# A change to a kernel

A Trainium2 kernel in Tile. Each change is traced through the code before it is run; then its result is given, and at the end why.

## The inputs

From the reference program:

~~~python
kernel_name = 'mk_seq_postln_d2_jaxref_r8_07a1cf'
~~~

The reference program's inputs, by name, type and shape:

~~~text
L0_attn_x: float32 [2, 1024, 128]
L0_attn_mask: bool [256, 256]
L0_attn_Wq: float32 [128, 128]
L0_attn_Wk: float32 [128, 128]
L0_attn_Wv: float32 [128, 128]
L0_attn_Wout: float32 [128, 128]
L0_ffn_wqkv: float32 [2, 128, 1536]
L0_ffn_q_scale: float32 [2, 64]
L0_ffn_k_scale: float32 [2, 64]
L0_ffn_wo: float32 [2, 512, 128]
L0_ffn_ln_g: float32 [2, 128]
L0_ffn_ln_b: float32 [2, 128]
L0_ffn_w1: float32 [2, 128, 682]
L0_ffn_b1: float32 [2, 682]
L0_ffn_w2: float32 [2, 341, 128]
L0_ffn_b2: float32 [2, 128]
L1_attn_Wq: float32 [2, 128, 128]
L1_attn_Wk: float32 [128, 128]
L1_attn_Wv: float32 [128, 128]
L1_attn_Wo: float32 [128, 256]
L1_ffn_gate_w: float32 [128, 8]
L1_ffn_fc_w: float32 [8, 128, 512]
L1_ffn_proj_w: float32 [8, 512, 128]
~~~

## The kernel

This version passes the check below. Parts that the changes do not touch are left out, as marked.

~~~python
from contextlib import ExitStack
import concourse.bass as bass
import concourse.tile as tile
from concourse import mybir
from concourse._compat import with_exitstack
F32 = mybir.dt.float32
AF = mybir.ActivationFunctionType
ALU = mybir.AluOpType
AX = mybir.AxisListType
P = 128
B = 2
T = 1024
D = 128
NBLK = 2
NT = 4
# ... lines 16 to 20 left out
C_TRI, C_ONES, C_REG, C_LE, C_CAP, C_J, C_DEST, C_DUMP = (
    777, 905, 1033, 1041, 1105, 1121, 1143, 1175,
)
E = 8
REGION = 32
# ... lines 26 to 34 stand in the diff
def transformer_kernel(ctx: ExitStack, tc: tile.TileContext, a, out):
    nc = tc.nc
    blocks = [(b, hf) for hf in range(NBLK) for b in range(B)]
    cp = ctx.enter_context(tc.tile_pool(name="const", bufs=1))
    xp = ctx.enter_context(tc.tile_pool(name="x", bufs=3))
    sp = ctx.enter_context(tc.tile_pool(name="small", bufs=3))
    cst = cp.tile([P, C_ALL], F32, name="cst")
    nc.sync.dma_start(cst[:, :C_BAND], a["cst"][:, :C_BAND])
    x = {}
    for b, hf in blocks:
        x[b, hf] = xp.tile([P, NT, D], F32, tag=f"x{b}{hf}", name=f"x0_{b}{hf}")
    for hf in range(NBLK):
# ... lines 47 to 50 left out
    for n, w in enumerate(("Wq", "Wk", "Wv", "Wout")):
        nc.scalar.dma_start(wa[:, n, :], a[w])
    for hf in range(NBLK):
# ... lines 54 to 58 left out
    shift = cst[:, C_SH : C_SH + P]
    carry = cst[:, C_CARRY : C_CARRY + P]
# ... lines 61 to 67 left out
    def transpose_tiles(ps, src, n):
        for i in range(n):
            nc.tensor.transpose(ps[:, i * P : (i + 1) * P], src(i), ident)
    def norm_factors(y, n):
        st = sp.tile([P, n, 6], F32, tag="ln_st", name="ln_st")
        mv = sp.tile([P, n, 2], F32, tag="ln_mv", name="ln_mv")
        rs = sp.tile([P, n], F32, tag="ln_rs", name="ln_rs")
        for i in range(n):
            nc.vector.bn_stats(st[:, i, :], y[:, i, :])
        for i in range(n):
            nc.vector.bn_aggr(mv[:, i, :], st[:, i, :])
        nc.gpsimd.tensor_scalar_add(rs, mv[:, :, 1], EPS)
        nc.gpsimd.tensor_tensor(rs, rs, neghalf.to_broadcast([P, n]), ALU.pow)
        return mv, rs
    def norm_apply(o, y, factors, n):
        mv, rs = factors
        for i in range(n):
            nc.vector.tensor_scalar(
                o[:, i, :], y[:, i, :], mv[:, i, 0:1], rs[:, i : i + 1], ALU.subtract, ALU.mult
            )
    def layernorm(o, y, n):
        norm_apply(o, y, norm_factors(y, n), n)
    AHEAD = 7
    def first_attention(pool, pool2, psm, loads):
        def ring(name):
            return psm.tile([P, 512], F32, tag="ring", bufs=7, name=name)
# ... lines 94 to 97 left out
        for n in range(3):
            kt = pool.tile([P, T], F32, name=f"kTb{n}")
# ... lines 100 to 113 left out
        def prepare_x(b, hf):
# ... lines 115 to 122 left out
            part = xTs[b][:, hf * 512 : (hf + 1) * 512]
            (nc.vector.tensor_copy if hf else nc.scalar.copy)(part, ps)
        def project(b, hf, n):
            ps = ring("ps_qk")
            part = slice(hf * 512, (hf + 1) * 512)
# ... lines 128 to 132 left out
        def spread(u):
            b, g = divmod(u, 4)
            qa, qb = (qms[(2 * u + hf) % 4] for hf in range(2))
            for h in range(4):
                rows, to = slice(32 * g + 8 * h, 32 * g + 8 * h + 8), slice(32 * h, 32 * h + 8)
                nc.sync.dma_start(qa[to, :], alls[b][0][rows, :512])
                nc.sync.dma_start(kts[u % 3][to, :], alls[b][1][rows, :])
            for h in range(4):
                rows, to = slice(32 * g + 8 * h, 32 * g + 8 * h + 8), slice(32 * h, 32 * h + 8)
# ... lines 142 to 158 left out
        def max_score(m, h, j):
# ... lines 160 to 162 left out
            qt, kh, head = h // 4, h // 2 % 2, h % 2 + 2 * j
# ... lines 164 to 170 left out
            return lambda: nc.vector.reduce_max(mx[:, head, qt, kh : kh + 1], s, axis=AX.X)
        def max_row(m):
            nm = pool2.tile([P, 16], F32, tag="nm", name=f"nm{m}")
            nc.vector.tensor_reduce(
                nm, mxs.pop(m).rearrange("p h t k -> p (h t) k"), AX.X, ALU.max, negate=True
            )
            nms[m] = nm
        def max_shift(m):
            ps = ring("ps_nm")
            nc.tensor.transpose(ps[:16, :P], nms.pop(m), ident)
            row = pool2.tile([16, P], F32, tag="row", name=f"row{m}")
            nc.vector.tensor_copy(row, ps[:16, :P])
            nc.sync.dma_start(
                heads(qs[m])[:, 8:9, :].rearrange("h r (t c) -> h r t c", c=P), row
            )
# ... lines 186 to 192 stand in the diff
            nc.tensor.matmul(
                s, k[32 * head : 32 * head + 32, kt * P : (kt + 1) * P],
                q[32 * head : 32 * head + 32, :], start=True, stop=True,
            )
            pr = prs[m, kt]
            return lambda: nc.scalar.activation(pr[:, head, :], s, AF.Exp)
        def values(m, kt):
            b, g = divmod(m // 2, 4)
            if kt == 0:
                accs[m] = acc_tile("av")
            pr = prs.pop((m, kt))
            for h in range(4):
                nc.tensor.matmul(
                    accs[m][32 * h : 32 * h + 32, :], vps[b][:, kt, 4 * g + h, :], pr[:, h, :],
                    start=(kt == 0), stop=(kt == 7),
# ... lines 208 to 228 left out
        def finish_z(b, hf):
# ... lines 230 to 233 left out
            part = zTs[b][:, hf * 512 : (hf + 1) * 512]
            (nc.vector.tensor_copy if hf else nc.scalar.copy)(part, ps)
        def finish_out(b, hf):
# ... lines 237 to 248 left out
            xn = xp.tile([P, NT, D], F32, tag=f"x{b}{hf}", name=f"x1_{b}{hf}")
# ... lines 250 to 252 left out
        def at(step, f, *args):
            also.setdefault(step, []).append((f, args))
# ... lines 255 to 260 left out
        for hf in range(2):
# ... lines 262 to 270 left out
        for i, load in enumerate(loads):
# ... lines 272 to 275 left out
        for hf in range(2):
# ... lines 277 to 288 left out
        while i < len(stream) or due or also:
            t = stream[i][0] if i < len(stream) else 10 ** 6
            for group in (4, 3):
                part = stream[i : i + group]
# ... lines 293 to 296 left out
            while due and due[0][0] <= t:
                _, m, kt = due.pop(0)
                values(m, kt)
                if i >= len(stream) and kt == 7:
                    break
            last = due[0][0] if due else 10 ** 6
            for step in sorted(also):
                if step <= min(t, last):
                    for f, args in also.pop(step):
                        f(*args)
    HID = 341
    CH = [(0, 128), (128, 128), (256, 85)]
    def load_local(pool, layer, dma):
        w = {}
        for name, shape in (
# ... lines 312 to 318 stand in the diff
            dma(w["sc"][:, 0, n, :], row.to_broadcast([P, 64]))
            dma(w["sc"][:, 1, n, 0:32], row[:, 32:64].to_broadcast([P, 32]))
            dma(w["sc"][:, 1, n, 32:64], row[:, 0:32].to_broadcast([P, 32]))
        dma(w["wo"], a["wo"][layer].rearrange("(c p) d -> p c d", p=P))
        dma(w["w1"], a["w1"][layer])
        for c, (c0, m) in enumerate(CH):
            dma(w["w2"][:m, c, :], a["w2"][layer, c0 : c0 + m, :])
            for n in range(2):
                dma(
                    w["b1"][:m, n, c : c + 1],
                    a["b1"][layer, n * HID + c0 : n * HID + c0 + m].unsqueeze(1),
                )
        dma(w["b2"], a["b2"][layer : layer + 1, :].to_broadcast([P, D]))
# ... lines 332 to 337 stand in the diff
        def single(name):
            return psl.tile([P, 512], F32, tag="s", bufs=2, name=name)
        x_in = dict(x)
        tabls = []
        for layer in range(2):
            tabl = tab if layer else pool.tile([P, 8, 2, 2, 64], F32, name="tabl0")
            nc.gpsimd.tensor_mul(
                tabl.rearrange("p t a b d -> p t (a b d)"),
                tab.rearrange("p t a b d -> p t (a b d)"),
                ws[layer]["sc"].rearrange("p a b d -> p (a b d)").unsqueeze(1).to_broadcast([P, 8, 256]),
            )
            tabls.append(tabl)
        VB = 5
        vbufs, vhbufs = [], []
        for n in range(VB):
            v = pool.tile([P, 8, 65], F32, name=f"vb{n}")
            nc.gpsimd.memset(v[:, :, 64:65], 1.0)
            vbufs.append(v)
        for n in range(VB):
            vhbufs.append(pool.tile([P, 8, 65], F32, name=f"vh{n}"))
        N = 32
        tiles = [(layer, b, t) for layer in range(2) for t in range(8) for b in range(B)]
        hTs, x1s, lasts, st = {}, {}, {}, [{} for _ in range(N)]
        def head(layer, b, hf):
            xb = x[b, hf]
            hT = pool2.tile([P, 513], F32, tag="hT", name="hT", bufs=4)
            ps = single("ps_hT")
            transpose_tiles(ps, lambda i: xb[:, i, :], NT)
            nc.scalar.copy(hT[0:64, 0:512], ps[0:64, :])
            nc.vector.tensor_copy(hT[64:128, 1:513], ps[64:128, :])
            if hf == 0:
                nc.gpsimd.memset(hT[64:128, 0:1], 0.0)
            else:
# ... lines 371 to 442 stand in the diff
            s["hT"] = hTs[layer, b, t // NT][:, t % NT * P : (t % NT + 1) * P]
            ps = double("ps_qk2")
            for k in (1, 0):
                nc.tensor.matmul(
                    ps[:, k * 512 : (k + 1) * 512], s["hT"], w["wqkv"][:, k * 512 : (k + 1) * 512],
# ... lines 448 to 487 left out
        def factors(n):
# ... lines 489 to 543 left out
        def exps(n, ks):
            s = st[n]
            for k in ks:
                head = 2 * (k % 4) + k // 4
                nc.scalar.activation(
                    s["pm"][:, k, :], s["pm"][:, k, :], AF.Exp,
                    scale=s["rn"][:, head : head + 1], bias=s["nb"][:, k : k + 1],
# ... lines 551 to 569 left out
        def divide(n):
# ... lines 571 to 574 left out
            rs = sp.tile([P, 2, 4], F32, tag="rs", name="rs", bufs=4)
# ... lines 576 to 596 left out
        def add_x(n):
            layer, b, t = tiles[n]
            nc.vector.tensor_add(
                x1s[layer, b, t // NT][:, t % NT, :], st[n].pop("wo_ps")[:, :D],
                x_at[layer, b, t // NT][:, t % NT, :],
            )
        x_at = {(0, b, hf): x[b, hf] for b in range(B) for hf in range(NBLK)}
        early, turns, late = {}, {}, {}
        def at(when, step, f, *args):
            when.setdefault(step, []).append((f, args))
        def do(when, step):
            for f, args in when.pop(step, ()):
                f(*args)
        def next_head(layer, b, hf):
# ... lines 611 to 617 stand in the diff
                    at(late, last + 6, ff_shift, *block)
                    at(early, last + 7, ff_norm, *block)
                    at(late, last + 7, ff_turn, *block)
                    for c in range(3):
                        at(late, last + 8, ff_in, *block, c)
                    at(late, last + 9, ff_out, *block)
                    at(early, last + 10, ff_add, *block)
                    if layer == 0:
                        at(turns, last + 10, next_head, 1, b, hf)
                    else:
                        at(early, last + 10, last_norm, b, hf)
        for hf in range(NBLK):
            for b in range(B):
                head(0, b, hf)
# ... lines 632 to 638 stand in the diff
            run(scale_k, step - 1)
            run(add_x, step - 6)
            do(early, step)
            run(transpose_qk, step - 2)
            run(transpose_p, step - 4)
            do(turns, step)
# ... lines 645 to 650 left out
            run(outputs, step - 4)
            run(divide, step - 4)
            run(squares, step)
            run(project_v, step)
            run(keep_v, step)
# ... lines 656 to 662 stand in the diff
        vs = {b: pool.tile([P, 8, D], F32, name=f"vc{b}") for b in range(B)}
        xTs, ys, st = {}, {}, [{} for _ in range(N)]
        def head(b, hf):
            ps = single("ps_xTc")
            transpose_tiles(ps, lambda i: x[b, hf][:, i, :], NT)
            xTs[b, hf] = pool2.tile([P, 512], F32, tag="xTc", name="xTc", bufs=4)
            nc.scalar.copy(xTs[b, hf], ps)
            ys[b, hf] = pool2.tile([P, NT, D], F32, tag="yc", name=f"yc{b}{hf}", bufs=4)
        def project(n):
            b, t = tiles[n]
            hf, i = divmod(t, NT)
            ps = st[n]["ps"] = single("ps_qkv")
            nc.tensor.matmul(
                ps, xTs[b, hf][:, i * P : (i + 1) * P], wc, start=True, stop=True
# ... lines 677 to 716 left out
        def exps(n):
# ... lines 718 to 720 left out
            s["pc"] = pool2.tile([P, 2, T], F32, tag="pc", name="pc", bufs=2)
            s["sums"] = pool2.tile([P, 2], F32, tag="sumc", name="sumc", bufs=6)
            nmx = pool2.tile([P, 2], F32, tag="nmxc", name="nmxc", bufs=2)
            for k, ps in enumerate(s.pop("sc")):
                nc.vector.tensor_add(ps[:, n_k - P : n_k], ps[:, n_k - P : n_k], causal)
                nc.vector.tensor_reduce(nmx[:, k : k + 1], ps[:, :n_k], AX.X, ALU.max, negate=True)
                nc.scalar.activation(
                    s["pc"][:, k, :n_k], ps[:, :n_k], AF.Exp,
                    bias=nmx[:, k : k + 1], accum_out=s["sums"][:, k : k + 1],
# ... lines 730 to 756 left out
        def add_out(n):
# ... lines 758 to 761 left out
            for k in range(2):
                nc.tensor.matmul(
                    ps[:, k * P : (k + 1) * P], s["oT"][:, k, :], woc[:, k, :], start=True, stop=True
# ... lines 765 to 767 left out
            nc.vector.scalar_tensor_tensor(
                y, ps[:, :P], s["sums"][:, 0:1], x[b, hf][:, i, :], ALU.mult, ALU.add
            )
            nc.vector.scalar_tensor_tensor(
                y, ps[:, P:256], s["sums"][:, 1:2], y, ALU.mult, ALU.add
            )
        def run(f, n, *args):
            if 0 <= n < N:
                f(n, *args)
        def pair(f, p, *args):
            if 0 <= p < N // 2:
                f(p, *args)
# ... lines 780 to 810 stand in the diff
            else:
# ... lines 812 to 822 stand in the diff
                xe = self.st[g]["xe"] = pool.tile([P, 4, 2, W], F32, name=f"xe{g}")
                for k in range(2):
                    nc.gpsimd.memset(xe[:, :, k, D + 2 :], 1.0 - k)
                nc.gpsimd.tensor_copy(
                    xe[:, :, :, D + 1].rearrange("p n k -> p k n"),
                    cst[:, C_DEST : C_DEST + 32].rearrange("p (k n) -> p k n", k=2)[:, :, 4 * g : 4 * g + 4],
# ... lines 829 to 832 left out
        def stats(self, p, ys):
            s = self.pairs[p]
            s["ys"] = ys
            st6 = sp.tile([P, B, 6], F32, tag="r_st", name="r_st")
            mv = s["mv"] = sp.tile([P, B, 2], F32, tag="r_mv", name="r_mv")
            rs = s["rs"] = sp.tile([P, B], F32, tag="r_rs", name="r_rs")
# ... lines 839 to 854 left out
        def turn(self, p):
# ... lines 856 to 875 left out
        def choose(self, g):
# ... lines 877 to 880 left out
            rest = self.pool2.tile([P, 4, E], F32, tag="g_rest", name="g_rest", bufs=2)
            at = self.pool2.tile([P, 2, 4], F32, tag="g_at", name="g_at", bufs=2)
# ... lines 883 to 899 left out
        def ranks(self, g):
# ... lines 901 to 910 left out
        def place(self, g):
# ... lines 912 to 918 left out
            rows = self.pool2.tile([P, 2, 4, E], F32, tag="g_rows", name="g_rows", bufs=2)
            nc.vector.tensor_mul(rows, s["ohs"], rk.unsqueeze(1).to_broadcast([P, 2, 4, E]))
            row = s["row"] = self.pool2.tile([P, 2, 4], F32, tag="g_row", name="g_row", bufs=2)
            nc.vector.reduce_sum(row, rows, axis=AX.X)
# ... lines 923 to 926 left out
            nc.vector.tensor_mul(
                s["xe"][:, :, :, D].rearrange("p b k -> p k b"), s["ex"],
                sm.unsqueeze(1).to_broadcast([P, 2, 4]),
            )
        def scatter(self, g, h):
            s = self.st[g]
            for n in (2 * h, 2 * h + 1):
                for k in range(2):
                    nc.gpsimd.tensor_copy(s["idx"][:, k, n : n + 1], s["row"][:, k, n : n + 1])
                    i = apart("put", nc.gpsimd.indirect_dma_start(
                        out=self.xs,
# ... lines 938 to 946 stand in the diff
        def tile(self, shape, name):
            return self.pool.tile(shape, F32, name=name)
        def tiles_above(self, name, more):
            v = nc.vector
            n = self.tile([P, E], f"{name}_n")
            v.scalar_tensor_tensor(n, self.base, -float(more), self.const(C_REG, E), ALU.add, ALU.subtract)
            over = self.tile([P, E, 16], f"{name}_over")
            v.tensor_tensor(
                over, n.unsqueeze(2).to_broadcast([P, E, 16]),
                self.const(C_CAP, 16).unsqueeze(1).to_broadcast([P, E, 16]), ALU.is_gt,
            )
            v.reduce_sum(n, over, axis=AX.X)
            return n
        def ends(self, name, n):
            v = nc.vector
            upto = self.tile([P, E, E], f"{name}_upto")
            v.tensor_mul(upto, self.const(C_LE, E, E), n.unsqueeze(1).to_broadcast([P, E, E]))
            end = self.tile([P, E], f"{name}_end")
            v.reduce_sum(end, upto, axis=AX.X)
            return end
        def listed(self, name, number, end, step, start):
            v = nc.vector
            past = self.tile([P, number, E], f"{name}_past")
            v.tensor_tensor(
                past, end.unsqueeze(1).to_broadcast([P, number, E]),
                self.const(C_J, number).unsqueeze(2).to_broadcast([P, number, E]), ALU.is_le,
            )
            v.tensor_mul(past, past, step.unsqueeze(1).to_broadcast([P, number, E]))
            to = self.tile([P, number], f"{name}_to")
            v.reduce_sum(to, past, axis=AX.X)
            v.scalar_tensor_tensor(to, to, start, self.const(C_J, number), ALU.add, ALU.add)
# ... lines 978 to 1011 stand in the diff
        BUFS = 8
        def load(j):
# ... lines 1014 to 1020 stand in the diff
            )
            e = at >> (REGION.bit_length() - 1)
# ... lines 1023 to 1031 stand in the diff
            nc.tensor.transpose(ps[:, :P], s["x"][:, :D], ident)
            s["xT"] = pool2.tile([P, P], F32, tag="xTj", name="xTj", bufs=4)
            nc.vector.tensor_copy(s["xT"], ps[:, :P])
            no = s["no"] = sp.tile([P, 1], F32, tag="no", name="no", bufs=6)
            nc.vector.tensor_scalar(
                no, s["x"][:, D + 1 : D + 2], 0.0, cst[:, C_DUMP + j : C_DUMP + j + 1],
                ALU.is_equal, ALU.mult,
# ... lines 1039 to 1041 left out
            nc.scalar.activation(s["own"], s["x"][:, :D], AF.Identity, scale=s["x"][:, D + 2 : D + 3])
        def up(j):
            s = st[j]
            ps = double("ps_fc")
# ... lines 1046 to 1051 left out
            nc.scalar.activation(s["g"], ps[:, :512], AF.Gelu)
        def down(j):
            s = st[j]
            ps = single("ps_out")
# ... lines 1056 to 1061 left out
            nc.vector.scalar_tensor_tensor(
                y, ps[:, :D], s["x"][:, D : D + 1], s["own"], ALU.mult, ALU.add
            )
            to = sp.tile([P, 1], mybir.dt.int32, tag="to", name="to", bufs=6)
            nc.gpsimd.tensor_copy(to, s["no"])
# ... lines 1067 to 1077 stand in the diff
            if k == 1:
                route.logits(7)
                route.choose(GROUPS - 1)
            if k == 3:
                route.ranks(GROUPS - 1)
                route.place(GROUPS - 1)
# ... lines 1084 to 1124 stand in the diff
        loads.append(lambda: nc.sync.dma_start(*args))
    wlocal = tc.tile_pool(name="wlocal", bufs=1)
    wlp = wlocal.__enter__()
    ws = [load_local(wlp, 0, later)]
    tab = wlp.tile([P, 8, 2, 2, 64], F32, name="tab")
    later(tab, a["tab"].rearrange("(t p) a b d -> p t a b d", p=P))
    wc = wl.tile([P, 512], F32, name="wc")
    later(wc, a["wc"])
    cs = wl.tile([P, 8, 2, 64], F32, name="cs")
    later(cs, a["cs"].rearrange("(t p) s d -> p t s d", p=P))
    woc = wl.tile([P, 2, D], F32, name="woc")
    later(woc, a["woc"].rearrange("(n p) d -> p n d", p=P))
    gate = wl.tile([P, 8], F32, name="gate")
    later(gate, a["gate_w"])
    ws.append(load_local(wlp, 1, later))
    dr = ctx.enter_context(tc.tile_pool(name="dr", bufs=1, space=bass.MemoryType.DRAM))
    xs = dr.tile([E * REGION * P, W], F32, name="xs")
    yr = dr.tile([1 + 2 * ROWS + TILES * P, D], F32, name="yr")
    ew = dr.tile([E * P, 1024], F32, name="ew")
# ... lines 1144 to 1148 left out
    for e in range(E):
        later_too(xz[e, :, :16, :], zero.unsqueeze(1).to_broadcast([P, 16, W]))
        later_too(
            ew[e * P : (e + 1) * P, 512:].rearrange("p (c d) -> p c d", d=D),
            a["proj_w"][e].rearrange("(c p) d -> p c d", p=P),
        )
    later_too(xz[E - 1, :, REGION - 1, :], zero)
    later_too(ew[:, :512], a["fc_w"].rearrange("e p f -> (e p) f"))
    ordered = {mybir.EngineType.PE, mybir.EngineType.Activation, mybir.EngineType.DVE}
    with (
        tc.tile_pool(name="a1", bufs=1) as p1, tc.tile_pool(name="a2", bufs=2) as p2,
        tc.tile_pool(name="psm", bufs=1, space=bass.MemoryType.PSUM) as psm,
        tc.manual_schedule(engines=ordered | {mybir.EngineType.SP}),
    ):
        first_attention(p1, p2, psm, loads)
    with (
        tc.tile_pool(name="l1", bufs=1) as p1, tc.tile_pool(name="l2", bufs=1) as p2,
# ... lines 1166 to 1172 stand in the diff
        tc.tile_pool(name="psc", bufs=1, space=bass.MemoryType.PSUM) as psc,
        tc.manual_schedule(engines=ordered | {mybir.EngineType.Pool, mybir.EngineType.SP}),
    ):
        def double(name):
            return psc.tile([P, 1024], F32, tag="d", bufs=2, name=name)
# ... lines 1178 to 1185 stand in the diff
    cst = np.zeros((P, C_ALL), f)
    i = np.arange(P)
    cst[:, C_ID : C_ID + P] = np.eye(P, dtype=f)
    cst[i[:-1], C_SH + i[1:]] = 1.0
    cst[P - 1, C_CARRY] = 1.0
    c, q = np.arange(P), i % 64
    in_band = (c[None] >= q[:, None]) & (c[None] <= q[:, None] + 64)
    cst[:, C_BAND : C_BAND + P] = np.where(in_band, f(0), f(MASKED))
    cst[:, C_BAND0 : C_BAND0 + P] = np.where(
        in_band & ((c[None] >= 64) | (i[:, None] >= 64)), f(0), f(MASKED)
    )
    cst[:, C_CAUSAL : C_CAUSAL + P] = np.where(i[None] <= i[:, None], f(0), f(MASKED))
    cst[:, C_REV : C_REV + 8] = 8 - np.arange(8)
    cst[:, C_ONE] = i % 32 == 8
    cst[:, C_TRI : C_TRI + P] = i[:, None] < i[None]
    cst[:, C_ONES : C_ONES + P] = 1.0
    e = np.arange(E)
# ... lines 1203 to 1209 stand in the diff
    cst[:, C_DUMP : C_DUMP + TILES] = 1 + 2 * ROWS + np.arange(TILES)[None] * P + i[:, None]
    t = np.arange(T, dtype=f)
    half = np.arange(0, 64, 2, dtype=f)
    freqs = t[:, None] * (f(1.0) / f(10000.0) ** (half / f(64)))[None]
    base = (half + f(0.4 * 64)) / f(1.4 * 64)
    scale = base[None] ** ((t - f(T // 2)) / f(32))[:, None]
    cos, sin = np.cos(freqs), np.sin(freqs)
    tab = np.zeros((T, 2, 2, 64), f)
    for n, s in enumerate((scale * f(8.0), f(1.0) / scale)):
        tab[:, 0, n, :32] = tab[:, 0, n, 32:] = cos * s
        tab[:, 1, n, 32:] = sin * s
        tab[:, 1, n, :32] = -sin * s
    pos = np.arange(0, D, 2, dtype=f)
    ang = t[:, None] * (f(10000.0) ** (f(-2.0) * pos / f(D)))[None]
    cs = np.stack([np.cos(ang), np.sin(ang)], axis=1).astype(f)
    return {"cst": cst, "tab": tab, "cs": cs}
# ... lines 1226 to 1256 left out
~~~

## The check

Each version is built for the chip and then run in the instruction-level simulator with its race detector on. The run must end, and the outputs must be finite and agree with the reference within bounds. A version can fail by a data race, a semaphore race, a deadlock, NaN or inf, wrong values, a read of memory that it has not written, or a refusal by the build. The simulator fills memory that was never written with NaN and refuses most reads of bytes that still belong to an earlier tile. Tile gives a tile its slot at its first write; tiles of one tag take their slots in the order in which the code first writes them, while other ready work may be reordered; a deadlock over slots is found when the kernel is built.

## Change 1, to the kernel above

~~~diff
--- before.py
+++ after.py
@@ -26,9 +26,8 @@
 ROWS = B * T
 GROUPS = 4
 SOON = 3
-FIRST = 17
-MORE = 22
-TILES = FIRST + MORE
+PARTS = (9, 8, 22)
+TILES = sum(PARTS)
 W = D + 16
 C_ALL = C_DUMP + TILES
 @with_exitstack
@@ -186,7 +185,7 @@
         prs, accs, avs = {}, {}, {}
         def exp_score(m, h, j):
             q, k = qs[m], kts[m // 2 % 3]
-            kt, head = h // 2, 1 - h % 2 + 2 * j
+            kt, head = h // 2, (h + AHEAD + 1) % 2 + 2 * j
             if h % 2 == 0 and j == 0:
                 prs[m, kt] = pool2.tile([P, 4, 512], F32, tag="pr", name="pr", bufs=5)
             s = ring("s_exp")
@@ -312,7 +311,8 @@
             ("wqkv", [P, 1536]), ("wo", [P, 4, D]), ("w1", [P, 2 * HID]), ("w2", [P, 3, D]),
             ("b1", [P, 2, 3]), ("b2", [P, D]), ("lng", [P, 1]), ("lnb", [P, 1]), ("sc", [P, 2, 2, 64]),
         ):
-            w[name] = pool.tile(shape, F32, tag=f"{name}{layer}", name=f"{name}_{layer}")
+            stays = layer == 1 and name not in ("wqkv", "wo", "sc")
+            w[name] = (wl if stays else pool).tile(shape, F32, tag=f"{name}{layer}", name=f"{name}_{layer}")
         dma(w["wqkv"], a["wqkv"][layer])
         for n, s in enumerate(("q_scale", "k_scale")):
             row = a[s][layer : layer + 1, :]
@@ -332,6 +332,77 @@
         dma(w["lng"], a["ln_g"][layer].unsqueeze(1))
         dma(w["lnb"], a["ln_b"][layer].unsqueeze(1))
         return w
+    def feed_forward(pool2, single, double, ws, x1s, lasts):
+        ffs = {}
+        def ff_shift(layer, b, hf):
+            x1 = x1s[layer, b, hf]
+            sh = single("ps_sh")[:, :256].rearrange("p (t d) -> p t d", d=64)
+            nc.tensor.matmul(sh, shift, x1[:, :, 64:128], start=True, stop=False)
+            nc.tensor.matmul(sh[:, 1:4, :], carry, x1[:, 0:3, 64:128], start=False, stop=(hf == 0))
+            if hf:
+                nc.tensor.matmul(
+                    sh[:, 0, :], carry, lasts[layer, b], start=False, stop=True
+                )
+            else:
+                lasts[layer, b] = xp.tile([P, 64], F32, tag="last", name="last", bufs=2)
+                nc.gpsimd.tensor_copy(lasts[layer, b], x1[:, 3, 64:128])
+            h = pool2.tile([P, NT, D], F32, tag="h", name="h", bufs=2)
+            nc.gpsimd.tensor_copy(h[:, :, 0:64], x1[:, :, 0:64])
+            nc.vector.tensor_copy(h[:, :, 64:128], sh)
+            ffs[layer, b, hf] = {"h": h, "ln": norm_factors(h, NT)}
+        def ff_norm(layer, b, hf):
+            f = ffs[layer, b, hf]
+            norm_apply(f["h"], f["h"], f["ln"], NT)
+        def ff_turn(layer, b, hf):
+            f, w = ffs[layer, b, hf], ws[layer]
+            ps = single("ps_hn")
+            transpose_tiles(ps, lambda i: f["h"][:, i, :], NT)
+            hnT = pool2.tile([P, 512], F32, tag="hnT", name="hnT")
+            nc.scalar.activation(hnT, ps, AF.Identity, scale=w["lng"], bias=w["lnb"])
+            xb2 = pool2.tile([P, NT, D], F32, tag="xb2", name="xb2", bufs=2)
+            nc.gpsimd.tensor_add(xb2, x1s[layer, b, hf], w["b2"].unsqueeze(1).to_broadcast([P, NT, D]))
+            f["hnT"], f["xb2"], f["mts"] = hnT, xb2, []
+        def ff_in(layer, b, hf, c):
+            f, w = ffs[layer, b, hf], ws[layer]
+            c0, m = CH[c]
+            ps = double("ps_w1")
+            for n in range(2):
+                nc.tensor.matmul(
+                    ps[:m, n * 512 : (n + 1) * 512],
+                    w["w1"][:, n * HID + c0 : n * HID + c0 + m], f["hnT"], start=True, stop=True,
+                )
+            gl = pool2.tile([P, 512], F32, tag="gl", name="gl", bufs=2)
+            nc.scalar.activation(gl[:m], ps[:m, 512:], AF.Gelu, bias=w["b1"][:m, 1, c : c + 1])
+            mt = pool2.tile([P, 512], F32, tag=f"mt{c}", name=f"mt{c}", bufs=1)
+            nc.vector.scalar_tensor_tensor(
+                mt[:m], ps[:m, :512], w["b1"][:m, 0, c : c + 1], gl[:m], ALU.add, ALU.mult
+            )
+            f["mts"].append(mt)
+        def ff_out(layer, b, hf):
+            f, w = ffs[layer, b, hf], ws[layer]
+            ps = single("ps_w2")
+            for i in range(NT):
+                for c, (c0, m) in enumerate(CH):
+                    nc.tensor.matmul(
+                        ps[:, i * P : (i + 1) * P], f["mts"][c][:m, i * P : (i + 1) * P],
+                        w["w2"][:m, c, :], start=(c == 0), stop=(c == 2),
+                    )
+            f["ps"] = ps
+        def ff_add(layer, b, hf):
+            f = ffs.pop((layer, b, hf))
+            x2 = xp.tile([P, NT, D], F32, tag=f"x{b}{hf}", name=f"xf_{b}{hf}")
+            nc.vector.tensor_add(x2, f["ps"].rearrange("p (t d) -> p t d", d=D), f["xb2"])
+            x[b, hf] = x2
+        return ff_shift, ff_norm, ff_turn, ff_in, ff_out, ff_add
+    def last_sum(x_in, b, hf):
+        y = xp.tile([P, NT, D], F32, tag="y", bufs=2, name=f"yl{b}{hf}")
+        nc.gpsimd.tensor_add(y, x[b, hf], x_in[b, hf])
+        factors = norm_factors(y, NT)
+        def normed():
+            xn = xp.tile([P, NT, D], F32, tag=f"x{b}{hf}", name=f"x2_{b}{hf}")
+            norm_apply(xn, y, factors, NT)
+            x[b, hf] = xn
+        return normed
     def local_layers(pool, pool2, psl, ws, tab):
         def double(name):
             return psl.tile([P, 1024], F32, tag="d", bufs=3, name=name)
@@ -371,72 +442,12 @@
                 nc.gpsimd.tensor_copy(hT[64:128, 0:1], hTs[layer, b, 0][64:128, 512:513])
             hTs[layer, b, hf] = hT
             x1s[layer, b, hf] = xp.tile([P, NT, D], F32, tag=f"x{b}{hf}", name=f"xl_{b}{hf}")
-        ffs = {}
-        def ff_shift(layer, b, hf):
-            x1 = x1s[layer, b, hf]
-            sh = single("ps_sh")[:, :256].rearrange("p (t d) -> p t d", d=64)
-            nc.tensor.matmul(sh, shift, x1[:, :, 64:128], start=True, stop=False)
-            nc.tensor.matmul(sh[:, 1:4, :], carry, x1[:, 0:3, 64:128], start=False, stop=(hf == 0))
-            if hf:
-                nc.tensor.matmul(
-                    sh[:, 0, :], carry, lasts[layer, b], start=False, stop=True
-                )
-            else:
-                lasts[layer, b] = pool2.tile([P, 64], F32, tag="last", name="last", bufs=4)
-                nc.gpsimd.tensor_copy(lasts[layer, b], x1[:, 3, 64:128])
-            h = pool2.tile([P, NT, D], F32, tag="h", name="h", bufs=2)
-            nc.gpsimd.tensor_copy(h[:, :, 0:64], x1[:, :, 0:64])
-            nc.vector.tensor_copy(h[:, :, 64:128], sh)
-            ffs[layer, b, hf] = {"h": h, "ln": norm_factors(h, NT)}
-        def ff_norm(layer, b, hf):
-            f = ffs[layer, b, hf]
-            norm_apply(f["h"], f["h"], f["ln"], NT)
-        def ff_turn(layer, b, hf):
-            f, w = ffs[layer, b, hf], ws[layer]
-            ps = single("ps_hn")
-            transpose_tiles(ps, lambda i: f["h"][:, i, :], NT)
-            hnT = pool2.tile([P, 512], F32, tag="hnT", name="hnT")
-            nc.scalar.activation(hnT, ps, AF.Identity, scale=w["lng"], bias=w["lnb"])
-            xb2 = pool2.tile([P, NT, D], F32, tag="xb2", name="xb2", bufs=2)
-            nc.gpsimd.tensor_add(xb2, x1s[layer, b, hf], w["b2"].unsqueeze(1).to_broadcast([P, NT, D]))
-            f["hnT"], f["xb2"], f["mts"] = hnT, xb2, []
-        def ff_in(layer, b, hf, c):
-            f, w = ffs[layer, b, hf], ws[layer]
-            c0, m = CH[c]
-            ps = double("ps_w1")
-            for n in range(2):
-                nc.tensor.matmul(
-                    ps[:m, n * 512 : (n + 1) * 512],
-                    w["w1"][:, n * HID + c0 : n * HID + c0 + m], f["hnT"], start=True, stop=True,
-                )
-            gl = pool2.tile([P, 512], F32, tag="gl", name="gl", bufs=2)
-            nc.scalar.activation(gl[:m], ps[:m, 512:], AF.Gelu, bias=w["b1"][:m, 1, c : c + 1])
-            mt = pool2.tile([P, 512], F32, tag=f"mt{c}", name=f"mt{c}", bufs=1)
-            nc.vector.scalar_tensor_tensor(
-                mt[:m], ps[:m, :512], w["b1"][:m, 0, c : c + 1], gl[:m], ALU.add, ALU.mult
-            )
-            f["mts"].append(mt)
-        def ff_out(layer, b, hf):
-            f, w = ffs[layer, b, hf], ws[layer]
-            ps = single("ps_w2")
-            for i in range(NT):
-                for c, (c0, m) in enumerate(CH):
-                    nc.tensor.matmul(
-                        ps[:, i * P : (i + 1) * P], f["mts"][c][:m, i * P : (i + 1) * P],
-                        w["w2"][:m, c, :], start=(c == 0), stop=(c == 2),
-                    )
-            f["ps"] = ps
-        def ff_add(layer, b, hf):
-            f = ffs.pop((layer, b, hf))
-            x2 = xp.tile([P, NT, D], F32, tag=f"x{b}{hf}", name=f"xf_{b}{hf}")
-            nc.vector.tensor_add(x2, f["ps"].rearrange("p (t d) -> p t d", d=D), f["xb2"])
-            x[b, hf] = x2
+        ff_shift, ff_norm, ff_turn, ff_in, ff_out, ff_add = feed_forward(
+            pool2, single, double, ws, x1s, lasts
+        )
         def last_norm(b, hf):
-            y = xp.tile([P, NT, D], F32, tag="y", bufs=2, name=f"yl{b}{hf}")
-            nc.gpsimd.tensor_add(y, x[b, hf], x_in[b, hf])
-            xn = xp.tile([P, NT, D], F32, tag=f"x{b}{hf}", name=f"x2_{b}{hf}")
-            layernorm(xn, y, NT)
-            x[b, hf] = xn
+            normed = last_sum(x_in, b, hf)
+            normed()
         def project(n):
             layer, b, t = tiles[n]
             s, w = st[n], ws[layer]
@@ -611,7 +622,7 @@
             x_at[layer, b, hf] = x[b, hf]
             head(layer, b, hf)
         for layer in range(2):
-            for hf in range(2):
+            for hf in range(2 - layer):
                 for b in range(B):
                     last = 16 * layer + 8 * hf + 6 + b
                     block = (layer, b, hf)
@@ -632,7 +643,7 @@
         def run(f, n, *args):
             if 0 <= n < N:
                 f(n, *args)
-        for step in range(N + 10):
+        for step in range(N + 6):
             run(keys_before, step - 2)
             run(factors, step - 1)
             run(rotate_sum, step - 1)
@@ -656,7 +667,8 @@
             run(add_out, step - 5)
             do(late, step)
         assert not early and not turns and not late
-    def second_attention(pool, pool2, single, double, route, wc, woc, cs):
+        return x_in, x1s, lasts
+    def second_attention(pool, pool2, poolf, single, double, route, wc, woc, cs, ws, left):
         N = 16
         tiles = [(b, t) for t in range(8) for b in range(B)]
         kTs = {b: pool.tile([P, T], F32, name=f"kTc{b}") for b in range(B)}
@@ -780,31 +792,65 @@
         def group(f, g, *args):
             if 0 <= g < SOON:
                 f(g, *args)
+        x_in, x1s, lasts = left
+        ff_shift, ff_norm, ff_turn, ff_in, ff_out, ff_add = feed_forward(
+            poolf, single, double, ws, x1s, lasts
+        )
+        early, middle, late, normed = {}, {}, {}, {}
+        def at(when, step, f, *args):
+            when.setdefault(step, []).append((f, args))
+        def do(when, step):
+            for f, args in when.pop(step, ()):
+                f(*args)
+        def sum_up(b):
+            normed[b] = last_sum(x_in, b, 1)
+        for b in range(B):
+            block, first = (1, b, 1), 2 * b
+            at(late, b, ff_shift, *block)
+            at(early, b + 1, ff_norm, *block)
+            at(late, b + 1, ff_turn, *block)
+            at(late, first + 2, ff_in, *block, 0)
+            at(late, first + 2, ff_in, *block, 1)
+            at(middle, first + 3, ff_in, *block, 2)
+            at(late, first + 3, ff_out, *block)
+            at(early, first + 4, ff_add, *block)
+            at(early, first + 4, sum_up, b)
+            at(early, first + 5, lambda b=b: normed[b]())
+            at(middle, first + 5, head, b, 1)
         for b in range(B):
             head(b, 0)
-        for step in range(N + 5):
+        def one(step, run_experts):
             p, odd = divmod(step - 6, 2)
-            if step in (3, 5):
-                head((step - 3) // 2, 1)
+            end = step >= N + 2
             run(project, step)
             run(transpose_p, step - 3)
             run(rotate, step)
             run(transpose_qk, step - 1)
+            do(early, step)
             if odd:
                 pair(route.norm, p)
-            if not odd and p % 2 == 0:
+            if not odd and p % 2 == 0 and not end:
                 group(route.ranks, p // 2 - 1)
                 group(route.place, p // 2 - 1)
-                if p // 2 == SOON:
-                    route.table_soon()
+                if p // 2 == 2:
+                    route.table(0)
                 group(route.scatter, p // 2 - 1, 0)
             if odd and p % 2 == 0:
                 group(route.scatter, p // 2 - 1, 1)
+            if step == N:
+                run_experts(0)
+            do(middle, step)
             run(scores, step - 2)
-            if odd:
+            if odd and not end:
                 pair(route.turn, p)
             run(exps, step - 2)
             run(outputs, step - 4)
+            if end and not odd:
+                group(route.ranks, p // 2 - 1)
+                group(route.place, p // 2 - 1)
+                group(route.scatter, p // 2 - 1, 0)
+            if end and odd:
+                pair(route.turn, p)
             run(add_out, step - 5)
             if odd:
                 pair(route.logits, p)
@@ -812,11 +858,24 @@
                 pair(lambda p: route.stats(p, [ys[b, p // NT][:, p % NT, :] for b in range(B)]), p)
             if odd and p % 2:
                 group(route.choose, p // 2)
+            do(late, step)
+        def rest(run_experts):
+            for step in range(FF_STEPS, N + 5):
+                one(step, run_experts)
+        FF_STEPS = 8
+        for step in range(FF_STEPS):
+            one(step, None)
+        assert not early and not middle and not late
+        return rest
     class Route:
         def __init__(self, pool, pool2, single, gate, xs):
             self.pool, self.pool2, self.single, self.gate, self.xs = pool, pool2, single, gate, xs
             self.base = pool.tile([P, E], F32, name="base")
             nc.vector.tensor_copy(self.base, cst[:, C_REG : C_REG + E])
+            self.tabs = {}
+            self.used = pool.tile([P, E + 1], F32, name="used")
+            nc.vector.memset(self.used[:, :E], 0.0)
+            nc.vector.memset(self.used[:, E:], 1000.0)
             self.pairs = [{} for _ in range(2 * GROUPS)]
             self.st = [{} for _ in range(GROUPS)]
             for g in range(GROUPS):
@@ -938,9 +997,9 @@
                         out_offset=bass.IndirectOffsetOnAxis(ap=s["idx"][:, k, n : n + 1], axis=0),
                         in_=s["xe"][:, n, k, :], in_offset=None,
                     ))
-                    if g >= SOON:
-                        tc.declare_no_dep(i, group="soon", reason="other rows")
-                        tc.add_to_no_dep_group("put late", i)
+                    for part in range(g - 1):
+                        tc.declare_no_dep(i, group=f"part {part}", reason="other rows")
+                    tc.add_to_no_dep_group(f"put {g}", i)
         def const(self, c, *n):
             v = cst[:, c : c + n[0] * (n[1] if len(n) > 1 else 1)]
             return v.rearrange("p (a b) -> p a b", a=n[0]) if len(n) > 1 else v
@@ -978,34 +1037,29 @@
             tab = self.pool.tile([P, number], mybir.dt.int32, name=f"{name}_tab")
             v.tensor_scalar(tab, to, float(E * REGION - 1), 0.0, ALU.min, ALU.add)
             return tab
-        def table_soon(self):
+        def table(self, part):
             v = nc.vector
-            full = self.tiles_above("s", P - 1)
-            end = self.ends("s", full)
-            step = self.tile([P, E], "s_step")
-            v.tensor_scalar(step, full, -1.0, float(REGION), ALU.mult, ALU.add)
-            self.soon = self.listed("s", FIRST, end, step, 0.0)
-            self.used = self.tile([P, E + 1], "used")
+            last = part == len(PARTS) - 1
+            name, number = f"t{part}", PARTS[part]
             used = self.used[:, :E]
-            v.memset(self.used[:, E:], 1000.0)
-            v.tensor_sub(used, full, end)
-            v.tensor_scalar(used, used, float(FIRST), 0.0, ALU.add, ALU.max)
-            v.tensor_tensor(used, used, full, ALU.min)
-        def table_rest(self):
-            v = nc.vector
-            n = self.tiles_above("r", 0)
-            v.tensor_sub(n, n, self.used[:, :E])
-            end = self.ends("r", n)
-            step = self.tile([P, E], "r_step")
-            v.tensor_sub(step, self.used[:, 1:], self.used[:, :E])
+            n = self.tiles_above(name, 0 if last else P - 1)
+            v.tensor_sub(n, n, used)
+            end = self.ends(name, n)
+            step = self.tile([P, E], f"{name}_step")
+            v.tensor_sub(step, self.used[:, 1:], used)
             v.scalar_tensor_tensor(step, step, float(REGION), n, ALU.add, ALU.subtract)
-            self.rest = self.listed("r", MORE, end, step, self.used[:, 0:1])
+            self.tabs[part] = self.listed(name, number, end, step, self.used[:, 0:1])
+            if not last:
+                v.tensor_sub(end, n, end)
+                v.tensor_scalar(end, end, float(number), 0.0, ALU.add, ALU.max)
+                v.tensor_tensor(end, end, n, ALU.min)
+                v.tensor_add(used, used, end)
     def apart(group, inst):
         i = inst.ins
         tc.declare_no_dep(i, group=group, reason="disjoint rows")
         tc.add_to_no_dep_group(group, i)
         return i
-    def experts(pool2, single, double, route, ew, xs, yr):
+    def experts(pool2, pool3, single, double, route, ew, xs, yr):
         xst = xs.rearrange("(n p) c -> n p c", p=P)
         ewt = ew.rearrange("(e p) c -> e p c", p=P)
         st = [{} for _ in range(TILES)]
@@ -1014,7 +1068,9 @@
             s = st[j]
             s["x"] = pool2.tile([P, W], F32, tag="xj", name="xj", bufs=BUFS)
             s["w"] = pool2.tile([P, 1024], F32, tag="wj", name="wj", bufs=BUFS)
-            tab = route.soon[0:1, j : j + 1] if j < FIRST else route.rest[0:1, j - FIRST : j - FIRST + 1]
+            part = 0 if j < PARTS[0] else 1 if j < PARTS[0] + PARTS[1] else 2
+            n = j - sum(PARTS[:part])
+            tab = route.tabs[part][0:1, n : n + 1]
             at = nc.values_load(
                 tab, engines=[mybir.EngineType.SP], min_val=0, max_val=E * REGION - 1,
                 skip_runtime_bounds_check_because="the table is bounded when it is written",
@@ -1023,9 +1079,9 @@
             e.max_val = E - 1
             nc.sync.dma_start(s["w"], ewt[bass.ds(e, 1)].rearrange("o p c -> (o p) c"))
             i = nc.sync.dma_start(s["x"], xst[bass.ds(at, 1)].rearrange("o p c -> (o p) c")).ins
-            if j < FIRST:
-                tc.declare_no_dep(i, group="put late", reason="full without them")
-                tc.add_to_no_dep_group("soon", i)
+            for g in range(part + 2, GROUPS):
+                tc.declare_no_dep(i, group=f"put {g}", reason="full without it")
+            tc.add_to_no_dep_group(f"part {part}", i)
         def turn(j):
             s = st[j]
             ps = single("ps_xj")
@@ -1067,11 +1123,23 @@
             apart("out", nc.gpsimd.indirect_dma_start(
                 out=yr, out_offset=bass.IndirectOffsetOnAxis(ap=to, axis=0), in_=y, in_offset=None,
             ))
-        for j in range(BUFS):
-            load(j)
-        for k in range(TILES + 1):
+        def begin(n):
+            for j in range(n, n + BUFS):
+                load(j)
+        def run_all(n):
+            if n is not None:
+                begin(n)
+                return
+            for k in range(TILES + 1):
+                between(k)
+                for f, j in ((up, k), (turn, k + 2), (down, k - 1), (load, k - 1 + BUFS)):
+                    if 0 <= j < TILES and (f is not load or k):
+                        f(j)
+            finish()
+        def between(k):
             if k == 0:
                 route.norm(7)
+                route.table(1)
                 turn(0)
                 turn(1)
                 route.turn(7)
@@ -1084,41 +1152,40 @@
                 route.scatter(GROUPS - 1, 0)
             if k == 5:
                 route.scatter(GROUPS - 1, 1)
-                route.table_rest()
-            for f, j in ((up, k), (turn, k + 2), (down, k - 1), (load, k - 1 + BUFS)):
-                if 0 <= j < TILES and (f is not load or k):
-                    f(j)
-        parts = {}
-        for b in range(B):
-            both = pool2.tile([P, 2, T], F32, tag="pc", name="part", bufs=2)
-            for hf in range(NBLK):
-                for k, queue in enumerate((nc.sync, nc.scalar)):
-                    part = parts[b, hf, k] = both[:, hf, k * 512 : k * 512 + 512].rearrange(
-                        "p (t d) -> p t d", d=D
+                route.table(2)
+        def finish():
+            parts = {}
+            for b in range(B):
+                both = pool3.tile([P, 2, T], F32, tag="pc", name="part", bufs=2)
+                for hf in range(NBLK):
+                    for k, queue in enumerate((nc.sync, nc.scalar)):
+                        part = parts[b, hf, k] = both[:, hf, k * 512 : k * 512 + 512].rearrange(
+                            "p (t d) -> p t d", d=D
+                        )
+                        r0 = 1 + k * ROWS + b * T + hf * 512
+                        queue.dma_start(part, yr[r0 : r0 + 512].rearrange("(t p) d -> p t d", p=P))
+            facts = {}
+            def end(b, hf):
+                y = parts[b, hf, 0]
+                mv, rs = facts[b, hf]
+                shift = sp.tile([P, NT], F32, tag="shift", name="shift")
+                nc.vector.scalar_tensor_tensor(shift, mv[:, :, 0], -1.0, rs, ALU.mult, ALU.mult)
+                for i in range(NT):
+                    nc.scalar.activation(
+                        y[:, i, :], y[:, i, :], AF.Identity, bias=shift[:, i : i + 1], scale=rs[:, i : i + 1]
                     )
-                    r0 = 1 + k * ROWS + b * T + hf * 512
-                    queue.dma_start(part, yr[r0 : r0 + 512].rearrange("(t p) d -> p t d", p=P))
-        facts = {}
-        def end(b, hf):
-            y = parts[b, hf, 0]
-            mv, rs = facts[b, hf]
-            shift = sp.tile([P, NT], F32, tag="shift", name="shift")
-            nc.vector.scalar_tensor_tensor(shift, mv[:, :, 0], -1.0, rs, ALU.mult, ALU.mult)
-            for i in range(NT):
-                nc.scalar.activation(
-                    y[:, i, :], y[:, i, :], AF.Identity, bias=shift[:, i : i + 1], scale=rs[:, i : i + 1]
-                )
-            nc.sync.dma_start(
-                out[b, hf * 512 : (hf + 1) * 512].rearrange("(t p) d -> p t d", p=P), y
-            )
-        order = [(b, hf) for b in range(B) for hf in range(NBLK)]
-        for n, (b, hf) in enumerate(order):
-            y = parts[b, hf, 0]
-            nc.vector.tensor_add(y, y, parts[b, hf, 1])
-            facts[b, hf] = norm_factors(y, NT)
-            if n:
-                end(*order[n - 1])
-        end(*order[-1])
+                nc.sync.dma_start(
+                    out[b, hf * 512 : (hf + 1) * 512].rearrange("(t p) d -> p t d", p=P), y
+                )
+            order = [(b, hf) for b in range(B) for hf in range(NBLK)]
+            for n, (b, hf) in enumerate(order):
+                y = parts[b, hf, 0]
+                nc.vector.tensor_add(y, y, parts[b, hf, 1])
+                facts[b, hf] = norm_factors(y, NT)
+                if n:
+                    end(*order[n - 1])
+            end(*order[-1])
+        return run_all
     wl = ctx.enter_context(tc.tile_pool(name="wl", bufs=1))
     loads = []
     def later(*args):
@@ -1166,7 +1233,7 @@
         tc.tile_pool(name="psl", bufs=1, space=bass.MemoryType.PSUM) as psl,
         tc.manual_schedule(engines=ordered | {mybir.EngineType.Pool}),
     ):
-        local_layers(p1, p2, psl, ws, tab)
+        left = local_layers(p1, p2, psl, ws, tab)
     wlocal.__exit__(None, None, None)
     with (
         tc.tile_pool(name="c1", bufs=1) as p1, tc.tile_pool(name="c2", bufs=1) as p2,
@@ -1178,8 +1245,12 @@
         def single(name):
             return psc.tile([P, 512], F32, tag="s", bufs=4, name=name)
         route = Route(p1, p2, single, gate, xs)
-        second_attention(p1, p2, single, double, route, wc, woc, cs)
-        experts(p2, single, double, route, ew, xs, yr)
+        with tc.tile_pool(name="cf", bufs=1) as pf:
+            rest = second_attention(p1, p2, pf, single, double, route, wc, woc, cs, ws, left)
+        with tc.tile_pool(name="ce", bufs=1) as pe:
+            run_experts = experts(pe, p2, single, double, route, ew, xs, yr)
+            rest(run_experts)
+            run_experts(None)
 def _constants():
     import numpy as np
     f = np.float32
@@ -1203,7 +1274,7 @@
     cst[:, C_REG : C_REG + E] = e * (REGION * P)
     cst[:, C_LE : C_LE + E * E] = (e[None] <= e[:, None]).reshape(-1)
     cst[:, C_CAP : C_CAP + 16] = np.arange(16) * P
-    cst[:, C_J : C_J + MORE] = np.arange(MORE)
+    cst[:, C_J : C_J + PARTS[2]] = np.arange(PARTS[2])
     for k in range(2):
         for n in range(16):
             cst[:, C_DEST + 16 * k + n] = 1 + k * ROWS + (n % 2) * T + n // 2 * P + i
~~~

### Trace

1. Hunks in order.
 - Constants: `FIRST, MORE` become `PARTS = (9, 8, 22)`; `TILES` stays 39.
 - `exp_score`: head order now uses `AHEAD`.
 - `load_local`: most layer-1 weights move to pool `wl`.
 - `feed_forward` and `last_sum` are pulled out; tag `last` moves to `xp`, bufs 2.
 - `local_layers`: layer 1 half 1 loses its feed-forward; the loop is `N + 6`; three dicts are returned.
 - `second_attention`: takes that feed-forward, tables and expert loads, with end steps reordered.
 - `Route`: `used` is made early; `table(part)` replaces two functions; no-dep groups become per part.
 - `experts`: split into `begin`, `between`, `finish`; pools `cf`, then `ce`.
 - `C_J` has 22 columns, as before.

2. Head order. `(h + AHEAD + 1) % 2` with AHEAD 7 is `(h + 8) % 2 = h % 2`. For h = 0, 1 and j = 0, 1 the heads are 0, 2, 1, 3 in some order, so every slice of `pr` is still written. `prs[m, kt]` is made at h even, j = 0, before either use. Closed.

3. Is the trimmed local loop long enough? The last scheduled layer-1 block is hf 0, b 1: `last = 16 + 6 + 1 = 23`, and its final entry is step 33. `add_x` runs at `step - 6`, and tile 31 needs step 37. `range(38)` ends at 37. The assertion on empty dicts holds.

4. Does the moved feed-forward complete in time? Block b = 0: shift at late 0, norm at early 1, turn at late 1, `ff_in` 0 and 1 at late 2, `ff_in` 2 at middle 3, out at late 3, add at early 4, normed at early 5, head at middle 5. Block b = 1: shift 1, turn 2, `ff_in` at late 4 and middle 5, out at late 5, add 6, normed 7, head 7. `mt{c}` has one buffer; block 0 reads it in `ff_out` at step 3, before block 1 writes at step 4. `project(8)` first needs `xTs[0, 1]` at step 8. All entries are used by step 7, and `FF_STEPS = 8`. Closed.

5. `lasts[1, b]` comes from tag `last`, bufs 2. The first writes are layer 0 b0, b1, then layer 1 b0, b1. The latter two need the layer-0 readers `ff_shift(0, b, 1)` done, which were issued earlier. The layer-1 pair stays in `xp`, which outlives the local pools, and `w1`, `w2`, `b1`, `b2`, `lng`, `lnb` of layer 1 sit in `wl`. Closed. The SBUF total cannot be formed from the printed lines.

6. Are the parts' sizes justified? Each group carries 8 token tiles with two choices each, 1024 entries a side taken together as 4 groups of 4096 / 4 = 1024. After groups 0 and 1: 2048 entries, full tiles at least (2048 - 8 * 127) / 128 = 8.06, so 9. After group 2: (3072 - 1016) / 128 = 16.06, so 17 = 9 + 8. In the end at most 32 + 7 = 39 tiles. The sizes fit exactly, with no spare tile.

7. Table arithmetic. `used` starts at 0 with a 1000 sentinel. `table(0)` subtracts it, lists 9, and then adds `min(max(n - end + 9, 0), n)`. The step between experts is `used[e+1] - used[e] + 32 - n`, which matches old `table_rest`. Closed.

8. Load order. `table(0)` is at step 14 (p = 4, `p // 2 == 2`), after `ranks(1)` and `place(1)`. `run_experts(0)` at step 16 issues loads 0 to 7, all part 0. Load 8 comes at k = 1, and load 9 at k = 2, after `table(1)` at k = 0. Part 0 skips `put 2` and `put 3`, whose rows lie above the counted full tiles. Closed.

9. Route calls by step. `one` runs steps 8 to 20, since `N + 5 = 21`.
 - Step 14: p = 4, not end: `ranks(1)`, `place(1)`, `scatter(1, 0)`.
 - Step 16: p = 5, so `p % 2 == 0` stops it.
 - Step 17: p = 5 odd: `choose(2)`.
 - Step 18: `divmod(12, 2) = (6, 0)`, end true: `ranks(2)`, `place(2)`, `scatter(2, 0)`.
 - Step 19: p = 6, odd: `scatter(2, 1)`.
 - Step 20: `divmod(14, 2) = (7, 0)`, end true.

10. Step 20 again. The new guard is `if end and not odd:`, with no `p % 2 == 0`. The calls are `group(route.ranks, p // 2 - 1)` with 7 // 2 - 1 = 2, and `0 <= 2 < SOON` holds. So `ranks(2)`, `place(2)` and `scatter(2, 0)` run a second time. The removed code had `if not odd and p % 2 == 0`, which rejected p = 7.

11. Is a repeat harmless? `self.base` is one tile, set to `C_REG` once, and `tiles_above` takes every expert's count from it. It must therefore advance once per group. The lines that advance it are left out; they lie in `choose`, `ranks` or `place`. `ranks` and `place` turn `base` into rows, so the update most naturally follows there. If it is there, group 2 is counted twice. If it is in `choose`, the repeat rewrites the same rows with the same data.

12. Following the first case: `table(1)` and `table(2)` see 3072 + 1024 and then 4096 + 1024 = 5120 entries. 5120 / 128 = 40, and the sum of ceilings is at least 40, typically about 44 over eight experts. `TILES` is 39, so at least one tile, typically several, is never loaded. Those are the last tiles of the last experts, where group 3's entries lie. The duplicated half of group 2 writes its outputs to the same `yr` rows, and unfilled rows carry the zeros laid at the start and go to the dump rows. The dropped entries have no other writer.

13. What reads them? `finish` loads all rows of both halves of `yr` from row 1 on. Rows of dropped entries were never stored. No printed line clears `yr`; lines 1144 to 1148 are left out. Unwritten DRAM is NaN in the simulator, and `finish` reads it.

14. Does the repeat race or block first? The second scatter's rows start past the first's, group 3 starts past both, and `idx`, `row` and `xe` are tiles whose accesses Tile orders. `g_rows` and `g_row` have two buffers and earlier readers are already issued. No cycle appears. On GpSimd the repeat is ordinary traffic; the Trainium skill requires indices unique within one indirect DMA, and each of these still names distinct rows.

15. Weighing: the one fault is the repeated placement of group 2 at step 20, deterministic on every schedule. Its damage depends on the unseen update of `base`; a dictionary entry popped there would stop the build instead. The likely result is too many tiles for the 39 slots, with `yr` rows left unwritten and read as NaN. Finite wrong values are next in line.

Verdict before the run: it produces NaN or inf (chance of passing: 14 in 100).

### Result

The version failed with a data race.

~~~text
RaceCondition: Single-core race (core 0)
WRITE(yr_114) without proper synchronization with prior op WRITE(yr_114) that updates DMASW7_49 to 96, but this WRITE only waited on DMASW7_49 >= 80. Both are SDMA packets (numbered per (queue, engine) ring, over the whole run, in the order their producers registered them): prior is packet #47 on SWDGE queue 0 (qPoolDynamic) engine 15; current is packet #49 on SWDGE queue 0 (qPoolDynamic) engine 8: different SDMA engines of one queue, and nothing but a waited semaphore orders packets across engines. Remedy: wait the earlier DMA's semaphore before issuing the later one, or keep every packet of  [cut]
Prior Instruction I-11050 :  PL DMACopy wait:S[Pool_49]>=406 out=[dt.float32@yr_114_set:[[128, 9089], [1, 128]]] in=[dt.float32@yj_11044_set:[[128, 128], [1, 128]], dt.int32@to_11046_set:[[1, 128], [1, 1]], R[Pool_last_index_11048]] queue=qPoolDynamic mode=Copy oob_is_err=True cce_op=AluOpType.bypass single_packet=False ant_dge_precooked=False  update:S[DMASW7_49]+=16
Current Instruction I-11120 :  PL DMACopy wait:S[Pool_49]>=408 out=[dt.float32@yr_114_set:[[128, 9089], [1, 128]]] in=[dt.float32@yj_11114_set:[[128, 128], [1, 128]], dt.int32@to_11116_set:[[1, 128], [1, 1]], R[Pool_last_index_11118]] queue=qPoolDynamic mode=Copy oob_is_err=True cce_op=AluOpType.bypass single_packet=False ant_dge_precooked=False  update:S[DMASW1_49]+=16
~~~

## Trying a fix

Step 10: group 2 placed twice likely gives one entry two `xs` rows, so I-11050 and I-11120 both store its `yr` row. `apart("out", ...)` drops their ordering: I-11120 waits for `DMASW7_49` at 80, not 96. Restoring `p % 2 == 0` keeps rows disjoint; the remedy line is cut.

~~~diff
--- before.py
+++ after.py
@@ -846,5 +846,5 @@
             run(exps, step - 2)
             run(outputs, step - 4)
-            if end and not odd:
+            if end and not odd and p % 2 == 0:
                 group(route.ranks, p // 2 - 1)
                 group(route.place, p // 2 - 1)
~~~

Step 18 has p = 6 and still places group 2; step 20 has p = 7 and is now skipped, so every `yr` destination has one writer and at most 39 tiles are needed. The other even and odd calls each run once per group or pair. No tile or space is added. The remaining risk is a fault hidden behind the race, in the later table loads, the group 3 scatter or `finish`; the recounted order there is sound, so passing is likely. Chance of passing: 83 in 100.

The patched version passed the check.

The check confirms that step 20's repeat brought the race about: with the one added test the version passes. It is a cure that adds no wait and keeps the change whole, since step 18 still places group 2 after the scores. That `base` advances before the repeat stays a guess at left-out lines, and the lost tiles of step 12 were not shown by any run. The patched version was not run on a chip.

## Why change 1 failed

The deciding rule, from the message and the Trainium skill's DMA page alike: sharing one queue does not order DMAs' writes across SDMA engines; the message's remedy is to wait the earlier DMA's semaphore before issuing the later one. `apart` declares that wait away, which holds while each destination has one tile; before the change, `not odd and p % 2 == 0` protected that.

On a chip the racing writes are unordered too, though they likely carry equal data; the inflated count, 5120 entries against 39 * 128 = 4992, would likely lose tiles (not run).

The trace in hindsight. Steps 10 and 12 had the cause. Step 12 even says the duplicates write "to the same `yr` rows". Step 14 then dropped it: "each of these still names distinct rows". That tested uniqueness inside one DMA and the rows of `xs`, and never asked about two DMAs into `yr`, for which `tc.declare_no_dep(i, group=group, reason="disjoint rows")` removes the ordering. So step 15 and the verdict named NaN without weighing a race, and a race is what the run reported.

Step 6 also miscounts: "8 token tiles with two choices" would be 2048 entries. A group is 4 tiles, by `[P, 4, 2, W]`: 4 * 128 * 2 = 1024, the total it then used.

The predicted lost tiles and unwritten `yr` rows would follow from the same repeat. The patched version has no repeat and passes; no run showed those effects.

To carry over. When a rescheduled guard repeats a placement or scatter, follow the repeated destinations to every later DMA whose dependencies are declared absent for "disjoint rows". Unique indices within each DMA do not order two DMAs that name the same row.
